# A change to a kernel

A Trainium2 kernel in Tile for eight cores. Each change is traced through the code before it is run; then its result is given, and at the end why.

## The inputs

From the reference program:

~~~python
kernel_name = 'mk_conv_seq_d1_conv_nhwc256_f00ea6'
~~~

The reference program's inputs, by name, type and shape, before any split over the cores:

~~~text
x: bfloat16 [16, 64, 64, 256]
L0_conv_qkv_w: bfloat16 [256, 768]
L0_conv_qkv_b: bfloat16 [768]
L0_conv_proj_w: bfloat16 [256, 256]
L0_conv_proj_b: bfloat16 [256]
L0_conv_n1_w: bfloat16 [256]
L0_conv_n1_b: bfloat16 [256]
L0_conv_n2_w: bfloat16 [256]
L0_conv_n2_b: bfloat16 [256]
L0_conv_mlp_w1: bfloat16 [256, 512]
L0_conv_mlp_b1: bfloat16 [512]
L0_conv_mlp_w2: bfloat16 [512, 256]
L0_conv_mlp_b2: bfloat16 [256]
~~~

## The kernel

This version passes the check below.

~~~python
import numpy as np
import concourse.bass as bass
import concourse.tile as tile
from concourse import mybir
from concourse.libnrt import ArmIdentity
from concourse.kernels.custom_comms.operand import get_peer_info
BF = mybir.dt.bfloat16
F32 = mybir.dt.float32
U16 = mybir.dt.uint16
ACT = mybir.ActivationFunctionType
ALU = mybir.AluOpType
POOL = mybir.EngineType.Pool
SP = mybir.EngineType.SP
NARM = 512
Q0 = [0, 9, 18, 27, 36, 45, 54]
QN = [9, 9, 9, 9, 9, 9, 10]
K0 = [0, 8, 17, 26, 35, 44, 53]
GROUPS = [[0, 1, 2, 3], [4, 5, 6]]
STYPE = [0, 1, 1, 1, 1, 1, 2]
SCALE = 32 ** -0.5
BIG = -30000.0
def input_shard_spec():
    return {"x": (("core_a", "core_b", "hbm"), None, None, None)}
def _rel(s, i):
    return min(max(i - 1, 0), 61) - K0[s]
def _mask_tables():
    left = np.zeros((128, 128), np.float32)
    for r in range(9):
        for a in range(11):
            for b in range(11):
                if not (r <= a <= r + 2):
                    left[r, a * 11 + b] = BIG
                if not (r <= b <= r + 2):
                    left[9 + r, a * 11 + b] = BIG
    offs = {}
    cols = []
    o = 0
    for ty, s in ((0, 0), (1, 1), (2, 6)):
        for gi, g in enumerate(GROUPS):
            offs[(ty, gi)] = o
            for blk in g:
                for i in range(Q0[s], Q0[s] + QN[s]):
                    for j in range(Q0[blk], Q0[blk] + QN[blk]):
                        v = np.zeros(32, np.float32)
                        v[_rel(s, i)] = 1.0
                        v[9 + _rel(blk, j)] = 1.0
                        cols.append(v)
                        o += 1
    right = np.stack(cols, axis=1)
    l4 = np.zeros((128, 128), np.float32)
    r4 = np.zeros((128, o), np.float32)
    for g in range(4):
        l4[32 * g:32 * g + 32] = left[:32]
        r4[32 * g:32 * g + 32] = right
    return l4, r4, offs, o
def kernel(tc, ins, outs):
    nc = tc.nc
    I = {k.replace("L0_conv_", ""): v for k, v in ins.items()}
    x2d = I["x"].rearrange("b h w c -> (b h w) c")
    out2d = outs[0].rearrange("b h w c -> (b h w) c")
    l4, r4, moffs, mtot = _mask_tables()
    l4_d = nc.inline_tensor(l4, name="mask_left")
    r4_d = nc.inline_tensor(r4, name="mask_right")
    eye_d = nc.inline_tensor(np.eye(128, dtype=np.float32), name="eye128")
    log2pa = {}
    for k in range(NARM):
        a = ArmIdentity(k, n=NARM)
        log2pa[(a.node_id_4, a.logical)] = a.pa
    from contextlib import ExitStack
    es = ExitStack()
    with es:
        sb = lambda name, bufs: es.enter_context(tc.sbuf_pool(name=name, bufs=bufs))
        es.enter_context(tc.manual_schedule(engines={mybir.EngineType.Activation, mybir.EngineType.PE}))
        cp = sb("const", 1)
        xp = sb("xp", 16)
        hp = sb("hp", 3)
        h2p = sb("h2p", 4)
        qkp = sb("qkp", 2)
        wp_ = sb("wp_", 2)
        vp = sb("vp", 2)
        pp = sb("pp", 2)
        rp = sb("rp", 2)
        tp = sb("tp", 2)
        gp = sb("gp", 4)
        op = sb("op", 2)
        sp = sb("sp", 2)
        psS = es.enter_context(tc.psum_pool(name="psS", bufs=1))
        psO = es.enter_context(tc.psum_pool(name="psO", bufs=1))
        psW = es.enter_context(tc.psum_pool(name="psW", bufs=2))
        S = psS.tile([128, 4, 512], F32, name="S", tag="S")
        xT = [[xp.tile([128, 2, 512], BF, name=f"xT{i}_{j}", tag="xT") for j in range(8)] for i in range(2)]
        def load(img):
            for j in range(8):
                nc.sync.dma_start_transpose(xT[img][j][:], x2d[img * 4096 + j * 512: img * 4096 + (j + 1) * 512, :])
        def const(shape, dt, name):
            return cp.tile(shape, dt, name=name)
        wqkv_raw = gp.tile([128, 2, 768], BF, name="wqkv_raw", tag="G")
        w1_raw = gp.tile([128, 2, 512], BF, name="w1_raw", tag="G")
        wqkv = const([128, 2, 768], BF, "wqkv")
        wp = const([128, 2, 256], BF, "wp")
        w1 = const([128, 2, 512], BF, "w1")
        w2 = const([128, 4, 256], BF, "w2")
        vecs = const([128, 18], BF, "vecs")
        vecf = const([128, 18], F32, "vecf")
        b1c = const([128, 4], BF, "b1c")
        b2b = const([128, 2, 256], BF, "b2b")
        ident = const([128, 128], BF, "ident")
        ml = const([128, 128], BF, "ml")
        mr = const([128, mtot], BF, "mr")
        ones = const([128, 32], BF, "ones")
        qkb = const([128, 2], F32, "qkb")
        pbe = const([128, 2], F32, "pbe")
        b1e = const([128, 4], F32, "b1e")
        vbb = const([128, 2], BF, "vbb")
        SET = "natural_log_exp_and_others"
        def load(img, js):
            for j in js:
                nc.sync.dma_start_transpose(xT[img][j][:], x2d[img * 4096 + j * 512: img * 4096 + (j + 1) * 512, :])
        load(0, range(2))
        nc.scalar.preload_act_table_set(SET)
        with nc.allow_non_contiguous_dma("small vectors"):
            vec = lambda nm, c, n: nc.gpsimd.dma_start(vecs[:, c:c + n], I[nm].rearrange("(m p) -> p m", p=128))
            nc.sync.dma_start(wqkv_raw[:], I["qkv_w"].rearrange("(k p) m -> p k m", p=128))
            vec("n1_w", 0, 2)
            vec("n1_b", 2, 2)
            vec("qkv_b", 8, 6)
            load(0, range(2, 4))
            nc.gpsimd.dma_start(ml[:], l4_d[:])
            nc.gpsimd.dma_start(mr[:], r4_d[:])
            load(0, range(4, 8))
            vec("n2_w", 4, 2)
            vec("n2_b", 6, 2)
            vec("proj_b", 14, 2)
            nc.gpsimd.dma_start(ident[:], eye_d[:])
            nc.sync.dma_start(wp[:], I["proj_w"].rearrange("(k p) m -> p k m", p=128))
            nc.sync.dma_start(w1_raw[:], I["mlp_w1"].rearrange("(k p) m -> p k m", p=128))
            nc.sync.dma_start(w2[:], I["mlp_w2"].rearrange("(k p) m -> p k m", p=128))
            nc.sync.dma_start(b1c[:], I["mlp_b1"].rearrange("(m p) -> p m", p=128))
            for t in range(2):
                nc.sync.dma_start(b2b[:, t, :], I["mlp_b2"][:].partition_broadcast(128))
        load(1, range(8))
        nc.vector.memset(ones[:], 1.0)
        def fold0():
            nc.vector.tensor_copy(vecf[:, 0:4], vecs[:, 0:4])
            nc.vector.tensor_copy(vecf[:, 8:14], vecs[:, 8:14])
            for k in range(2):
                nc.vector.tensor_scalar(wqkv[:, k, :], wqkv_raw[:, k, :], vecf[:, k:k + 1], None, op0=ALU.mult)
        def fold_bias(dst, w, m, src, add):
            pb = psW.tile([128, 512], F32, name="pw", tag="w")
            for k in range(2):
                nc.tensor.matmul(pb[:, 0:1], w[:, k, m * 128:(m + 1) * 128], src[k], start=(k == 0), stop=(k == 1))
            nc.vector.tensor_tensor(dst, pb[:, 0:1], add, op=ALU.add)
        def fold1():
            n1b = [vecs[:, 2 + k:3 + k] for k in range(2)]
            for m in range(2):
                fold_bias(qkb[:, m:m + 1], wqkv_raw, m, n1b, vecf[:, 8 + m:9 + m])
            for m in range(2):
                fold_bias(vbb[:, m:m + 1], wqkv_raw, 4 + m, n1b, vecf[:, 12 + m:13 + m])
        def fold2():
            nc.vector.tensor_copy(vecf[:, 4:8], vecs[:, 4:8])
            nc.vector.tensor_copy(vecf[:, 14:16], vecs[:, 14:16])
            for k in range(2):
                nc.vector.tensor_scalar(w1[:, k, :], w1_raw[:, k, :], vecf[:, 4 + k:5 + k], None, op0=ALU.mult)
            for m in range(2):
                fold_bias(pbe[:, m:m + 1], wp, m, [vbb[:, k:k + 1] for k in range(2)], vecf[:, 14 + m:15 + m])
            for m in range(4):
                fold_bias(b1e[:, m:m + 1], w1_raw, m, [vecs[:, 6 + k:7 + k] for k in range(2)], b1c[:, m:m + 1])
        class Asinh:
            def __init__(self, dst, src, before=None, eng=None):
                self.dst, self.src, self.before = dst, src, before
                self.eng = eng or nc.gpsimd
            def prep(self):
                if self.before:
                    self.before()
                self.u = tp.tile([128, 2, 512], F32, name="u", tag="u")
                self.eng.tensor_tensor(self.u[:], self.src[:], self.src[:], op=ALU.mult)
            def p1(self):
                u, x = self.u, self.src
                nc.scalar.activation(u[:], u[:], ACT.Ln, bias=1.0)
                nc.scalar.activation(u[:], u[:], ACT.Exp, scale=0.5)
                sg = tp.tile([128, 2, 512], BF, name="sg", tag="sg")
                nc.vector.tensor_scalar(sg[:].bitcast(U16), x[:].bitcast(U16), 0x7FFF, None, op0=ALU.bitwise_and)
                nc.vector.tensor_tensor(u[:], sg[:], u[:], op=ALU.add)
            def p2(self):
                u, x = self.u, self.src
                sg = tp.tile([128, 2, 512], BF, name="sg", tag="sg")
                d = self.dst
                L = tp.tile([128, 2, 512], BF, name="L", tag="L")
                nc.scalar.activation(L[:], u[:], ACT.Ln)
                nc.vector.tensor_scalar(sg[:].bitcast(U16), x[:].bitcast(U16), 0x8000, 0x3F80, op0=ALU.bitwise_and, op1=ALU.bitwise_or)
                v = lambda t: t[:].rearrange("p k (r c) -> p k r c", c=64)
                self.eng.tensor_tensor(d, v(L), v(sg), op=ALU.mult)
        big = lambda nm: hp.tile([128, 64, 2, 64], BF, name=nm, tag="h")
        h1 = [None, None]
        A = [None, None]
        H2 = {}
        G = {}
        def a1(img, j, eng=None):
            return Asinh(h1[img][:, 8 * j:8 * j + 8].rearrange("p r k c -> p k r c"), xT[img][j], eng=eng)
        def proj(img, j):
            for m in range(2):
                ps = psW.tile([128, 512], F32, name="pw", tag="w")
                for hh in range(2):
                    nc.tensor.matmul(ps[:].rearrange("p (r c) -> p r c", c=64), wp[:, hh, m * 128:(m + 1) * 128],
                                     A[img][:, 8 * j:8 * j + 8, hh, :], start=(hh == 0), stop=(hh == 1))
                xt = xT[img][j]
                nc.vector.scalar_tensor_tensor(xt[:, m, :], ps[:], pbe[:, m:m + 1], xt[:, m, :], op0=ALU.add, op1=ALU.add)
        def a2(img, j):
            H2[img, j] = h = h2p.tile([128, 2, 512], BF, name=f"h2_{img}_{j}", tag="h2")
            return Asinh(h[:].rearrange("p k (r c) -> p k r c", c=64), xT[img][j], before=lambda: proj(img, j))
        def qkv(img, s):
            hv = h1[img]
            Kt = qkp.tile([128, 2, 7, 121], BF, name="Kt", tag="K")
            Qt = qkp.tile([128, 2, 640], BF, name="Qt", tag="Q")
            Vt = vp.tile([128, 7, 256], BF, name="Vt", tag="V")
            Wt = wp_.tile([128, 2, 7, 121], BF, name="Wt", tag="W")
            work = []
            def window(b):
                nc.gpsimd.tensor_copy(Wt[:, :, b, :].rearrange("p k (r c) -> p k r c", c=11),
                                      hv[:, K0[s]:K0[s] + 11, :, K0[b]:K0[b] + 11].rearrange("p r k c -> p k r c"))
            def kproj(hh, b0, nb):
                ps = psW.tile([128, 512], F32, name="pw", tag="w")
                for k in range(2):
                    nc.tensor.matmul(ps[:, :nb * 121], wqkv[:, k, (2 + hh) * 128:(3 + hh) * 128],
                                     Wt[:, k, b0:b0 + nb, :].rearrange("p b t -> p (b t)"), start=(k == 0), stop=(k == 1))
                nc.vector.tensor_copy(Kt[:, hh, b0:b0 + nb, :].rearrange("p b t -> p (b t)"), ps[:, :nb * 121])
            def qproj(hh, r0, nr):
                ps = psW.tile([128, 512], F32, name="pw", tag="w")
                for k in range(2):
                    nc.tensor.matmul(ps[:, :nr * 64].rearrange("p (r c) -> p r c", c=64), wqkv[:, k, hh * 128:(hh + 1) * 128],
                                     hv[:, Q0[s] + r0:Q0[s] + r0 + nr, k, :], start=(k == 0), stop=(k == 1))
                nc.vector.tensor_scalar(Qt[:, hh, r0 * 64:(r0 + nr) * 64], ps[:, :nr * 64], qkb[:, hh:hh + 1], None, op0=ALU.add)
            def vproj(b0, nb):
                ps = psW.tile([128, 512], F32, name="pw", tag="w")
                for b in range(nb):
                    for k in range(2):
                        nc.tensor.matmul(ps[:121, b * 256:(b + 1) * 256], Wt[:, k, b0 + b, :], wqkv[:, k, 512:768], start=(k == 0), stop=(k == 1))
                nc.vector.tensor_copy(Vt[:121, b0:b0 + nb, :], ps[:121, :nb * 256].rearrange("p (b c) -> p b c", b=nb))
            def w4():
                for b in range(7):
                    window(b)
            n2 = QN[s] - 5
            work = [w4,
                    lambda: (qproj(0, 0, 5), qproj(0, 5, n2)),
                    lambda: (qproj(1, 0, 5), qproj(1, 5, n2)),
                    lambda: (kproj(0, 0, 4), kproj(0, 4, 3)),
                    lambda: (vproj(0, 2), vproj(2, 2)),
                    lambda: (vproj(4, 2), vproj(6, 1)),
                    lambda: (kproj(1, 0, 4), kproj(1, 4, 3))]
            return (Qt, Kt, Vt), work
        class HG:
            def __init__(self, img, s, gi, hh, QKV):
                self.img, self.s, self.gi, self.hh = img, s, gi, hh
                self.Qt, self.Kt, self.Vt = QKV
                self.grp = GROUPS[gi]
                self.nr = QN[s]
                self.offs = {}
                o = 0
                for b in self.grp:
                    self.offs[b] = o
                    o += self.nr * QN[b]
                self.n = o
            def scores(self):
                n, nr, hh, offs = self.n, self.nr, self.hh, self.offs
                mo = moffs[(STYPE[self.s], self.gi)]
                Qv = self.Qt[:].rearrange("p h (r c) -> p h r c", c=64)
                for g in range(4):
                    nc.tensor.matmul(S[:121, g, :n], ml[32 * g:32 * g + 18, :121], mr[32 * g:32 * g + 18, mo:mo + n],
                                     start=True, stop=False, tile_position=(32 * g, 0))
                for b in self.grp:
                    w = QN[b]
                    for g in range(4):
                        nc.tensor.matmul(S[:121, g, offs[b]:offs[b] + nr * w],
                                         self.Kt[32 * g:32 * g + 32, hh, b, :],
                                         Qv[32 * g:32 * g + 32, hh, 0:nr, Q0[b]:Q0[b] + w],
                                         start=False, stop=(b == self.grp[-1]), tile_position=(32 * g, 0))
            def exp(self):
                n = self.n
                self.P = P = pp.tile([128, 4, 360], BF, name="P", tag="P")
                nc.scalar.activation(P[:121, :, :n], S[:121, :, :n], ACT.Exp, scale=SCALE)
            def pv(self):
                n, nr, hh, offs, P = self.n, self.nr, self.hh, self.offs, self.P
                self.O = O = psO.tile([128, 512], F32, name="O", tag="O")
                self.D = D = psO.tile([128, 512], F32, name="D", tag="D")
                for g in range(4):
                    nc.tensor.matmul(D[32 * g:32 * g + 32, :n], ones[:121, :32], P[:121, g, :n],
                                     start=True, stop=True, tile_position=(0, 32 * g))
                for b in self.grp:
                    w = QN[b]
                    for g in range(4):
                        nc.tensor.matmul(O[32 * g:32 * g + 32, offs[b]:offs[b] + nr * w],
                                         self.Vt[:121, b, hh * 128 + 32 * g:hh * 128 + 32 * g + 32],
                                         P[:121, g, offs[b]:offs[b] + nr * w],
                                         start=True, stop=True, tile_position=(0, 32 * g))
            def norm(self):
                n, nr, hh, s, O = self.n, self.nr, self.hh, self.s, self.O
                r = rp.tile([128, 360], F32, name="r", tag="r")
                nc.scalar.activation(r[:, :n], self.D[:, :n], ACT.Ln)
                nc.scalar.activation(r[:, :n], r[:, :n], ACT.Exp, scale=-1.0)
                rows = A[self.img][:, Q0[s]:Q0[s] + nr, hh]
                runs = [(0, 4)] if self.gi == 0 else [(4, 2), (6, 1)]
                for b0, nb in runs:
                    w, lo = QN[b0], self.offs[b0]
                    hi = lo + nb * nr * w
                    src = lambda t: t[:, lo:hi].rearrange("p (b r c) -> p b r c", b=nb, c=w)
                    nc.vector.tensor_tensor(rows[:, :, Q0[b0]:Q0[b0] + nb * w].rearrange("p r (b c) -> p b r c", c=w),
                                            src(O), src(r), op=ALU.mult)
        def mlp1(img, j):
            g = gp.tile([128, 4, 512], BF, name="G", tag="G")
            h2 = H2[img, j]
            for m in range(4):
                for k in range(2):
                    nc.tensor.matmul(S[:, m, :], w1[:, k, m * 128:(m + 1) * 128], h2[:, k, :], start=(k == 0), stop=(k == 1))
                nc.scalar.activation(g[:, m, :], S[:, m, :], ACT.Gelu, bias=b1e[:, m:m + 1])
            G[img, j] = g
        def gelu_batch(img, js):
            nc.scalar.preload_act_table_set("gelu_and_others")
            for j in js:
                mlp1(img, j)
            nc.scalar.preload_act_table_set(SET)
        def mlp2(img, j, i):
            g, xt = G[img, j], xT[img][j]
            ps = psW.tile([128, 512], F32, name="pw", tag="w")
            for t in range(2):
                for k in range(4):
                    nc.tensor.matmul(ps[:, t * 256:(t + 1) * 256], g[:, k, i * 256 + t:i * 256 + 256:2], w2[:, k, :], start=(k == 0), stop=False)
                for c in range(2):
                    nc.tensor.matmul(ps[:, t * 256 + c * 128:t * 256 + (c + 1) * 128],
                                     xt[:, c, i * 256 + t:i * 256 + 256:2], ident[:], start=False, stop=(c == 1))
            ot = op.tile([128, 512], BF, name="ot", tag="ot")
            nc.vector.tensor_tensor(ot[:], ps[:], b2b[:].rearrange("p t c -> p (t c)"), op=ALU.add)
            send(img, j * 512 + i * 256, ot)
        def send(img, tok, ot):
            st = sp.tile([128, 7, 512], BF, name="st", tag="st")
            dst = lambda q: out2d[(q * 2 + img) * 4096 + tok:(q * 2 + img) * 4096 + tok + 256, :].rearrange("(p t) c -> p (t c)", t=2)
            with tc.collective(replica_groups=[list(range(8))], shared_outs=[st[:]], sems=1, alternate_barrier_sems=True) as cc:
                sem = cc.sems[0]
                for arm in tc.SwitchCoreId([POOL, SP], n=NARM):
                    r = arm.logical % 8
                    base = arm.logical - r
                    root = log2pa[(arm.node_id_4, base)]
                    if r != 0:
                        pi = get_peer_info(arm.pa, root)
                        cc.remote_dma(st[:, r - 1, :], ot[:], remote_sem=sem, pid=pi.peer_pid,
                                      routing_id=pi.peer_routing_id, dma_engine_mask=pi.peer_dma_mask)
                    else:
                        tot = sum(bin(get_peer_info(log2pa[(arm.node_id_4, base + q)], arm.pa).peer_dma_mask).count("1") for q in range(1, 8))
                        cc.wait_entry_barrier(synchronizes=[st[:]])
                        cc.wait_inc(sem, tot, acquire=[st[:]])
                        nc.sync.dma_start(dst(0), ot[:])
                        for q in range(1, 8):
                            nc.sync.dma_start(dst(q), st[:, q - 1, :])
        class Fill:
            def __init__(self, units):
                self.todo = [*units]
                self.half = False
                self.ready = False
            def step(self):
                if not self.todo:
                    return
                unit = self.todo[0]
                if not self.half:
                    if not self.ready:
                        unit.prep()
                    unit.p1()
                    self.half = True
                    self.ready = False
                    if len(self.todo) > 1:
                        self.todo[1].prep()
                        self.ready = True
                else:
                    unit.p2()
                    self.half = False
                    self.todo.pop(0)
            def add(self, units):
                first = not self.todo
                self.todo += units
                if self.todo and not self.ready and not (self.half and len(self.todo) < 2):
                    self.todo[1 if self.half else 0].prep()
                    self.ready = True
            def drain(self, n=99):
                while self.todo and n:
                    self.step()
                    n -= 1
        fill = Fill([])
        h1[0] = big("h1_0")
        fill.add([a1(0, 0, nc.vector), a1(0, 1, nc.vector)])
        fill.drain(1)
        fold0()
        fold1()
        fill.drain()
        nxt, work = qkv(0, 0)
        for w in work:
            w()
        fill.add([a1(0, 2, nc.vector)])
        fill.drain()
        A[0] = big("A0")
        h1[1] = big("h1_1")
        units = {g: [] for g in range(14)}
        for c in range(3, 16):
            units[c - 3 if c < 9 else c - 4].append((a1, c // 8, c % 8))
        for c in range(6):
            units[1 + c].append((a2, 0, c))
            units[8 + c].append((a2, 1, c))
        units[7] += [(a2, 0, 6), (a2, 0, 7)]
        gelu_after = {4: (0, range(0, 4)), 7: (0, range(4, 8)), 11: (1, range(0, 4)), 13: (1, range(4, 6))}
        prev = None
        cur = [HG(0, 0, gi, hh, nxt) for hh in range(2) for gi in range(2)]
        cur[0].scores()
        pcs = []
        for g in range(14):
            img, s = divmod(g, 7)
            if g == 1:
                fold2()
            if g == 7:
                A[1] = big("A1")
            if g + 1 < 14:
                nxt, work = qkv(*divmod(g + 1, 7))
                work[0]()
                wq = work[1:]
                after = [HG(*divmod(g + 1, 7), gi, hh, nxt) for hh in range(2) for gi in range(2)]
            else:
                wq, after = [], []
            mine = units[g]
            steps = 2 * len(mine)
            quota = -(-len(pcs) // (min([b for b in gelu_after if b >= g]) - g + 1))
            first = 0 if quota > 3 else 1
            for i in range(4):
                hg = cur[i]
                hg.exp()
                if i < 3:
                    cur[i + 1].scores()
                elif after and g not in gelu_after:
                    after[0].scores()
                if prev:
                    prev.norm()
                if i == 0:
                    fill.add([f(a, b) for f, a, b in mine])
                if wq:
                    wq.pop(0)()
                hg.pv()
                prev = hg
                if wq and i < 2:
                    wq.pop(0)()
                if i >= first and pcs and quota > 0:
                    mlp2(*pcs.pop(0))
                    quota -= 1
                fill.drain((steps * (i + 1)) // 4 - (steps * i) // 4)
            cur = after
            if g in gelu_after:
                if g == 13:
                    prev.norm()
                    fill.add([a2(1, 6)])
                im, js = gelu_after[g]
                gelu_batch(im, js)
                pcs += [(im, j, i) for j in js for i in range(2)]
                if after:
                    after[0].scores()
        fill.add([a2(1, 7)])
        while pcs:
            mlp2(*pcs.pop(0))
        fill.drain()
        gelu_batch(1, range(6, 8))
        for j in (6, 7):
            for i in range(2):
                mlp2(1, j, i)
~~~

## The check

Each version is built for the chip and then run in the instruction-level simulator with its race detector on. The run must end, and the outputs must be finite and agree with the reference within bounds. A version can fail by a data race, a semaphore race, a deadlock, NaN or inf, wrong values, a read of memory that it has not written, or a refusal by the build. The simulator fills memory that was never written with NaN and refuses most reads of bytes that still belong to an earlier tile. Tile gives a tile its slot at its first write; tiles of one tag take their slots in the order in which the code first writes them, while other ready work may be reordered; a deadlock over slots is found when the kernel is built.

## Change 1, to the kernel above

~~~diff
--- before.py
+++ after.py
@@ -81,6 +81,7 @@
         pp = sb("pp", 2)
         rp = sb("rp", 2)
         tp = sb("tp", 2)
+        up = sb("up", 3)
         gp = sb("gp", 4)
         op = sb("op", 2)
         sp = sb("sp", 2)
@@ -172,7 +173,7 @@
             def prep(self):
                 if self.before:
                     self.before()
-                self.u = tp.tile([128, 2, 512], F32, name="u", tag="u")
+                self.u = up.tile([128, 2, 512], F32, name="u", tag="u")
                 self.eng.tensor_tensor(self.u[:], self.src[:], self.src[:], op=ALU.mult)
             def p1(self):
                 u, x = self.u, self.src
@@ -309,15 +310,22 @@
             g = gp.tile([128, 4, 512], BF, name="G", tag="G")
             h2 = H2[img, j]
             for m in range(4):
+                if m == 1:
+                    ps = psO.tile([128, 512], F32, name="O", tag="O")
+                elif m == 3:
+                    ps = psO.tile([128, 512], F32, name="D", tag="D")
+                else:
+                    ps = psW.tile([128, 512], F32, name="pw", tag="w")
                 for k in range(2):
-                    nc.tensor.matmul(S[:, m, :], w1[:, k, m * 128:(m + 1) * 128], h2[:, k, :], start=(k == 0), stop=(k == 1))
-                nc.scalar.activation(g[:, m, :], S[:, m, :], ACT.Gelu, bias=b1e[:, m:m + 1])
+                    nc.tensor.matmul(ps[:], w1[:, k, m * 128:(m + 1) * 128], h2[:, k, :], start=(k == 0), stop=(k == 1))
+                nc.scalar.activation(g[:, m, :], ps[:], ACT.Gelu, bias=b1e[:, m:m + 1])
             G[img, j] = g
         def gelu_batch(img, js):
             nc.scalar.preload_act_table_set("gelu_and_others")
             for j in js:
                 mlp1(img, j)
-            nc.scalar.preload_act_table_set(SET)
+            if max(js) < 7 or img == 0:
+                nc.scalar.preload_act_table_set(SET)
         def mlp2(img, j, i):
             g, xt = G[img, j], xT[img][j]
             ps = psW.tile([128, 512], F32, name="pw", tag="w")
@@ -351,59 +359,65 @@
                         for q in range(1, 8):
                             nc.sync.dma_start(dst(q), st[:, q - 1, :])
         class Fill:
-            def __init__(self, units):
-                self.todo = [*units]
-                self.half = False
-                self.ready = False
+            def __init__(self):
+                self.todo, self.pend, self.prepped, self.g = [], None, 0, -1
+            def add(self, g, make):
+                self.todo.append((g, make))
+            def prep_next(self):
+                if self.prepped == 0 and self.todo and self.todo[0][0] <= self.g:
+                    self.todo[0] = (self.todo[0][0], self.todo[0][1]())
+                    self.todo[0][1].prep()
+                    self.prepped = 1
             def step(self):
-                if not self.todo:
-                    return
-                unit = self.todo[0]
-                if not self.half:
-                    if not self.ready:
-                        unit.prep()
-                    unit.p1()
-                    self.half = True
-                    self.ready = False
-                    if len(self.todo) > 1:
-                        self.todo[1].prep()
-                        self.ready = True
-                else:
-                    unit.p2()
-                    self.half = False
-                    self.todo.pop(0)
-            def add(self, units):
-                first = not self.todo
-                self.todo += units
-                if self.todo and not self.ready and not (self.half and len(self.todo) < 2):
-                    self.todo[1 if self.half else 0].prep()
-                    self.ready = True
-            def drain(self, n=99):
-                while self.todo and n:
-                    self.step()
-                    n -= 1
-        fill = Fill([])
+                self.prep_next()
+                unit = self.todo.pop(0)[1]
+                self.prepped = 0
+                unit.p1()
+                self.prep_next()
+                old, self.pend = self.pend, unit
+                return old.p2 if old else lambda: None
+            def flush(self):
+                if self.pend:
+                    self.pend.p2()
+                self.pend = None
+            def run(self, n):
+                for _ in range(n):
+                    self.step()()
+        fill = Fill()
         h1[0] = big("h1_0")
-        fill.add([a1(0, 0, nc.vector), a1(0, 1, nc.vector)])
-        fill.drain(1)
+        for j in range(3):
+            fill.add(-1, lambda j=j: a1(0, j, nc.vector))
+        fill.run(1)
         fold0()
         fold1()
-        fill.drain()
+        fill.run(1)
+        fill.flush()
         nxt, work = qkv(0, 0)
         for w in work:
             w()
-        fill.add([a1(0, 2, nc.vector)])
-        fill.drain()
+        fill.run(1)
+        fill.flush()
         A[0] = big("A0")
         h1[1] = big("h1_1")
-        units = {g: [] for g in range(14)}
-        for c in range(3, 16):
-            units[c - 3 if c < 9 else c - 4].append((a1, c // 8, c % 8))
-        for c in range(6):
-            units[1 + c].append((a2, 0, c))
-            units[8 + c].append((a2, 1, c))
-        units[7] += [(a2, 0, 6), (a2, 0, 7)]
-        gelu_after = {4: (0, range(0, 4)), 7: (0, range(4, 8)), 11: (1, range(0, 4)), 13: (1, range(4, 6))}
+        count = {g: 0 for g in range(16)}
+        def unit(g, early, f, img, j):
+            fill.add(early, lambda: f(img, j))
+            count[g] += 1
+        for g in range(14):
+            if g < 6:
+                unit(g, g - 1, a1, (g + 3) // 8, (g + 3) % 8)
+            if 5 <= g < 12:
+                unit(g, g - 1, a1, 1, g - 4)
+            if 1 <= g < 7:
+                unit(g, g, a2, 0, g - 1)
+            if g == 7:
+                unit(g, g, a2, 0, 6)
+                unit(g, g, a2, 0, 7)
+            if g >= 8:
+                unit(g, g, a2, 1, g - 8)
+        unit(14, 14, a2, 1, 6)
+        unit(15, 14, a2, 1, 7)
+        gelu_after = {4: (0, range(0, 4)), 8: (0, range(4, 8)), 11: (1, range(0, 4))}
         prev = None
         cur = [HG(0, 0, gi, hh, nxt) for hh in range(2) for gi in range(2)]
         cur[0].scores()
@@ -421,10 +435,14 @@
                 after = [HG(*divmod(g + 1, 7), gi, hh, nxt) for hh in range(2) for gi in range(2)]
             else:
                 wq, after = [], []
-            mine = units[g]
-            steps = 2 * len(mine)
-            quota = -(-len(pcs) // (min([b for b in gelu_after if b >= g]) - g + 1))
+            slots = [[], [], [], []]
+            n = count[g]
+            for i in range(n):
+                slots[4 * i // n].append(0)
+                slots[(4 * i + 2) // n if n < 3 else (4 * i + 2) // n].append(1)
+            quota = -(-len(pcs) // (min([b for b in gelu_after if b >= g], default=13) - g + 1))
             first = 0 if quota > 3 else 1
+            p2 = None
             for i in range(4):
                 hg = cur[i]
                 hg.exp()
@@ -435,31 +453,42 @@
                 if prev:
                     prev.norm()
                 if i == 0:
-                    fill.add([f(a, b) for f, a, b in mine])
+                    fill.g = g
+                    fill.prep_next()
                 if wq:
                     wq.pop(0)()
                 hg.pv()
                 prev = hg
                 if wq and i < 2:
                     wq.pop(0)()
+                for kind in slots[i]:
+                    if kind == 0:
+                        p2 = fill.step()
+                    else:
+                        p2()
                 if i >= first and pcs and quota > 0:
                     mlp2(*pcs.pop(0))
                     quota -= 1
-                fill.drain((steps * (i + 1)) // 4 - (steps * i) // 4)
             cur = after
             if g in gelu_after:
-                if g == 13:
-                    prev.norm()
-                    fill.add([a2(1, 6)])
+                prev.norm()
+                prev = None
+                fill.flush()
                 im, js = gelu_after[g]
                 gelu_batch(im, js)
                 pcs += [(im, j, i) for j in js for i in range(2)]
-                if after:
-                    after[0].scores()
-        fill.add([a2(1, 7)])
+                after[0].scores()
+        prev.norm()
+        fill.g = 14
         while pcs:
             mlp2(*pcs.pop(0))
-        fill.drain()
+        fill.run(1)
+        gelu_batch(1, range(4, 6))
+        fill.run(1)
+        fill.flush()
+        for j in (4, 5):
+            for i in range(2):
+                mlp2(1, j, i)
         gelu_batch(1, range(6, 8))
         for j in (6, 7):
             for i in range(2):
~~~

### Trace

1. Hunks in order.
 - New SBUF pool `up`, bufs 3. Tag `u` ([128,2,512] F32) moves there from `tp` (bufs 2).
 - `mlp1` writes `psW` tag `w` for m=0,2, `psO` tag `O` for m=1 and `psO` tag `D` for m=3, in place of `S`.
 - `gelu_batch` skips the final table preload for image 1 when `max(js)` is 7.
 - `Fill` is rewritten: lazily made units, an `early` group per unit, and one unit's `p2` held in `pend`.
 - The opening is rewritten with `run` and `flush`, and the unit lists become `unit(...)` with `count`. `gelu_after` becomes 4, 8, 11.
 - The group loop gets `slots`, `step`, deferred `p2`, `prev.norm()` and `flush()` before each gelu batch, and a new tail.

2. Space. One `u` buffer is 2*512*4 = 4096 bytes per partition, and growth is one buffer. The large pools are xp 32768, hp 49152, gp 16384, sp 14336, tp with up 20480, qkp 11896, h2p 8192, vp 7168, wp_ 6776, pp 5760, rp 2880 and op 2048, with constants near 13700. The sum is about 191,500 bytes, against roughly 208 KiB usable in the Trainium skill's SBUF page. It fits.

3. PSUM in `mlp1`. S takes 4 banks, O and D one each, `w` two: 8 banks, unchanged. Each new tile is [128,512] F32, one full 2 KiB bank, and its first matmul has `start=(k == 0)`. Does the batch take O or D while the last head group still needs them? `prev.norm()` is now issued before `gelu_batch`, and `prev = None` follows, so the reads of O and D come first. That closes.

4. Can `Fill.step` pop a lambda that was never made? `prep_next` needs `self.todo[0][0] <= self.g`. In group g the steps pop `count[g]` units, with early g-1 or g, and `fill.g = g` is set at i=0. A lookahead into the next group finds an a1 with early g, or declines an a2. The next `prep_next` call then prepares it. After the loop `fill.g = 14` admits a2(1,6) and a2(1,7), both with early 14. No lambda reaches `p1`.

5. Slots by hand. For n=1, kind 0 is in slot 0 and kind 1 in slot 2. For n=2: 0 in slot 0, 1 in slot 1, 0 in slot 2, 1 in slot 3. For n=3: slot 0 has 0,1; slot 1 has 0; slot 2 has 1,0; slot 3 has 1. Every returned `p2` is called before the next step overwrites it. However, the returned one belongs to the previous unit: `old, self.pend = self.pend, unit`.

6. The opening. `run(1)` does p1 of a1(0,0). The second `run(1)` does p1 of a1(0,1) and p2 of a1(0,0), and `flush` does p2 of a1(0,1). Rows 0 to 15 of `h1[0]` are written. `qkv(0, 0)` reads rows 0 to 10, which is covered. The third `run(1)` and `flush` complete a1(0,2), so rows 0 to 23 are written and `pend` is None.

7. Group 0. `qkv(0,1)` reads window rows 8 to 18 and query rows 9 to 17, all written. `count[0]` is 1, and the unit is a1(0,3). Its `step` does p1 and sets `pend` to a1(0,3). `old` is None, so the return is `lambda: None`, and that empty call is what runs in slot 2. There is no flush, since 0 is not in `gelu_after`. At the end of group 0, a1(0,3)'s `p2` has not been issued, and `p2` holds the only write of its rows: `self.eng.tensor_tensor(d, v(L), v(sg), op=ALU.mult)` on `h1[img][:, 8 * j:8 * j + 8]`, rows 24 to 31.

8. Group 1. Are rows 24 to 31 read before that write? The loop first runs `nxt, work = qkv(*divmod(g + 1, 7))`, which is `qkv(0, 2)`, then `work[0]()`, which is `w4`. Each `window(b)` copies `hv[:, K0[s]:K0[s] + 11, ...]` with `K0[2] = 17`: rows 17 to 27. Rows 24 to 27 belong to a1(0,3). Its `p2` is returned only by the first `step` of group 1, in slot 0 after `exp`, and is called in slot 1. The seven window copies are therefore written earlier in the code than the write of the rows they read.

9. Could scheduling repair that order? Dependencies follow the order of the code, so the later multiply becomes a write after a read and waits for the copies. `h1_0` is the first tile of tag `h`, and no earlier instruction writes rows 24 to 27 of it. In the older code both steps of c=3 were drained in group 0, so the rows were ready. The new lag of one unit removes that margin. The copies read bytes never written, which the simulator holds as NaN.

10. Does the lag recur? In group 2, `qkv(0,3)` reads rows 26 to 36, hence tile 4. a1(0,4) steps in group 1 slot 0, and its p2 comes from the a2(0,0) step, called in slot 3 of group 1. That is in time. The miss is at group 1, where the preceding group had a single unit after a flush.

11. Tag `h2`, bufs 4. At g=8 `flush` writes H2(1,0) while H2(0,4) to H2(0,7) await `gelu_batch(0, 4..7)`. Is that a cycle? The writer is a Pool multiply, and the batch's PE matmuls need none of its result. The slot is freed by PE, so the multiply only waits. The `G` slots are also free in time: `quota` is 2 per group over groups 5 to 8, which drains 8 pieces before the batch.

12. Tail. Image 1's a2(1,5) gets its p2 in the `run(1)` before `gelu_batch(1, range(4, 6))`. a2(1,6) gets its p2 in the next `run(1)`, and a2(1,7) in `flush`. The missing last preload has no Ln or Exp after it. These close.

13. Weighing. The build finds no space or slot fault in the lines traced. The fault met first, on every schedule, is the read of `h1[0]` rows 24 to 27 by group 1's window copies, before their only write. The forecast is a read of memory never written.

Verdict before the run: it reads memory that it has not written, or goes out of bounds (chance of passing: 4 in 100).

### Result

The version read memory that it had not written, or went out of bounds.

~~~text
concourse.bass_interp.WorkerFailure: Worker process crashed during simulation: 1 (exit code 1), 2 (exit code 1), 3 (exit code 1), 4 (exit code 1), 5 (exit code 1), 6 (exit code 1), 7 (exit code 1), 8 (exit code 1)
Worker 1 raised RuntimeError: Attempt to read data for sbuf tensor h1_0_216 (id: 40) accessed memory that's partially uninitialized
(The other workers' errors are in this exception's `raised`, and on stderr.)
~~~

## Trying a fix

Step 8 found it: tensor `h1_0_216`, partially uninitialized, is `h1[0]`, whose rows 24 to 27 group 1's windows copy while a1(0,3) sits in `pend`. The message prints no rows. A repair must issue that `p2` before `qkv(0, 2)`; later groups' second unit already does this.

~~~diff
--- before.py
+++ after.py
@@ -426,4 +426,5 @@
             img, s = divmod(g, 7)
             if g == 1:
+                fill.flush()
                 fold2()
             if g == 7:
~~~

The flush writes rows 24 to 31 before `w4` reads 17 to 27. Group 1's first step then returns the empty call, and a2(0,0)'s step still completes a1(0,4). Recounted, every later window in both images has its tile. No tile or bank is added. The `h2` multiply at group 8 waits for a slot that the batch frees, which looks free of a cycle. Chance of passing: 85 in 100.

The patched version passed the check.

The pass confirms that issuing a1(0,3)'s `p2` before `qkv(0, 2)` removes the fault and that the `h2` wait at group 8 builds and runs; the patched version was not run on a chip. It is a cure, giving up only that unit's lag into group 1. A flush at the end of group 0 would also serve. "later groups' second unit already does this" is false for group 5: a1(1,1)'s `p2` comes from its third unit.

## Why change 1 failed

A read of a tile that its own core writes is safe only if the write of its bytes stands earlier in the code; Tile orders the pair as written. The old `Fill` drained both halves of each unit inside its group, which protected these rows. The `qproj` matmuls of `qkv(0, 2)` also read rows 24 to 26 too early. The code settles that a chip would be harmed too: the copies would take whatever bytes SBUF held into keys and values (not run).

The trace in hindsight. Steps 7 and 8 decided it. The message names the tensor and not the rows, and the patched version's pass bears out the rest. Step 10 counts only group 2 as in time; the recount in the fix extends this to the later groups, and the pass supports it. Step 11 holds. Group 8 has two units, a1(1,4) and a2(1,0): the first `step` returns the `p2` of a2(0,7), called in slot 1, the second returns that of a1(1,4), called in slot 3, and the flush then writes H2(1,0). That write waits for the slot of H2(0,4), whose readers come later in the code, in `gelu_batch`, and need none of its result; the patched version keeps this order. The 8 pieces at 2 per group over groups 5 to 8 also come out right. Step 13 goes too far in saying that the window copies meet the fault first "on every schedule": the `qproj` matmuls run on another engine, and the message does not name the reader. Its forecast of the class is right.

To carry over. When a pipeline change delays a unit's final write by one step, list at the end of every group the write that is still owed, and check that it stands in the code before the first reader of its bytes. A group with a single unit after a flush deserves special care, since its one step returns nothing.
